# A change to a kernel

A Trainium2 kernel in raw Bass. Each change is traced through the code before it is run; then its result is given, and at the end why.

## The inputs

From the reference program:

~~~python
kernel_name = 'mk_hybrid_d1_jaxref_r8_20dd0f'
~~~

The reference program's inputs, by name, type and shape:

~~~text
L0_attn_a_x: float32 [16, 256, 128]
L0_attn_a_Wq: float32 [128, 128]
L0_attn_a_bq: float32 [128]
L0_attn_a_Wk: float32 [128, 128]
L0_attn_a_bk: float32 [128]
L0_attn_a_Wv: float32 [128, 128]
L0_attn_a_bv: float32 [128]
L0_attn_a_Wo: float32 [128, 128]
L0_attn_a_bo: float32 [128]
L0_attn_b_c_attn_w: float32 [128, 384]
L0_attn_b_c_attn_b: float32 [384]
L0_attn_b_c_proj_w: float32 [128, 128]
L0_attn_b_c_proj_b: float32 [128]
L0_ffn_gate_w: float32 [64, 128]
L0_ffn_gate_bias: float32 [64]
L0_ffn_Wg: float32 [64, 88, 128]
L0_ffn_Wu: float32 [64, 88, 128]
L0_ffn_Wd: float32 [64, 128, 88]
L0_ffn_Sg: float32 [176, 128]
L0_ffn_Su: float32 [176, 128]
L0_ffn_Sd: float32 [128, 176]
~~~

## The kernel

This version passes the check below. Parts that the changes do not touch are left out, as marked.

~~~python
from contextlib import ExitStack
import numpy as np
import concourse.bass as bass
from concourse import mybir
F32 = mybir.dt.float32
F32R = mybir.dt.float32r
F16 = mybir.dt.float16
BF16 = mybir.dt.bfloat16
I32 = mybir.dt.int32
ACT = mybir.ActivationFunctionType
ALU = mybir.AluOpType
AX = mybir.AxisListType
P = 128
D = 128
BATCH, SEQ = 16, 256
TOKENS = BATCH * SEQ
TILE = 512
NTILES = TOKENS // TILE
# ... lines 19 to 21 left out
EXPERTS, INNER = 64, 88
GROUPS, GSIZE, TOP_GROUPS = 8, 8, 4
ROUTED = EXPERTS * INNER
SHARED = 2 * INNER
SHARED_UNITS = 2
# ... lines 27 to 31 left out
PAIRS = NSUBS // 2
U32 = mybir.dt.uint32
RUN = 4
TAIL = 2 * P
HALF = P // 2
SLOTS = 5
LOCAL = 304
LOCAL_PAD = 320
TILE_RUNS = 32
MTILES = 368
MGROUPS = MTILES // 4
DUMP = MTILES * TILE_RUNS
# ... lines 44 to 47 left out
UNITS = SHARED_UNITS * NTILES
EARLY = 8
UNIT = 8
XS, WS, HS, TS = 64.0, 16.0, 16.0, 64.0
GUW = 4 * INNER
YS = 16.0
ROUND = 12582912.0
FAR = 1024
# ... lines 56 to 106 left out
def layernorm(nc, g, tag, logits, ins=None, masks=False):
    with ExitStack() as ctx:
        def sb(n, s, d=F32): return ctx.enter_context(nc.sbuf_tensor(f"{tag}_{n}", s, d))
# ... lines 110 to 115 left out
        centred, squared, var_ready, log_ready, rstd_ready, normed, hi_ready, lo_ready = (
# ... lines 117 to 206 left out
        def _(dve):
            if first:
                dve.wait_ge(flow_hi, 1)
                dve.scalar_tensor_tensor(w16[:, 1, :], g.wqkv_a[:], WS, w16[:, 0, :], ALU.mult, ALU.subtract).then_inc(flow_lo, 1)
            for n in range(NTILES + 1):
# ... lines 212 to 221 left out
                if n < NTILES:
                    dve.wait_ge(rstd_ready, n + 1)
                    dve.wait_ge(centred, n + 1)
                    if n >= 3:
                        dve.wait_ge(hi_ready, n - 2)
                        dve.wait_ge(lo_ready, n - 2)
                    dve.tensor_tensor(xn[:, n % 3, :], centre[n % C], rstd[:, n % 2, :], ALU.mult).then_inc(normed, 1)
                if n >= 1:
# ... lines 230 to 233 left out
                    dve.scalar_tensor_tensor(g.xl[:, at], xn[:, m % 3, :], XS, g.xh[:, at], ALU.mult, ALU.subtract).then_inc(lo_ready, 1)
            if first:
                dve.wait_ge(bias_sum, 1)
                dve.tensor_tensor(g.bo_sum[:], g.bank[5][:, 0:1], g.bo_b[:], ALU.add).then_inc(weights_lo, 1)
        @block.gpsimd
        def _(pool):
            steps = [0]
            def then(ins):
                steps[0] += 1
                ins.then_inc(made, 1)
                pool.wait_ge(made, steps[0])
            for m in range(NTILES):
# ... lines 246 to 252 left out
                pool.tensor_scalar(g.xh[:, m * TILE:(m + 1) * TILE], xn[:, m % 3, :], XS, None, ALU.mult).then_inc(hi_ready, 1)
def routing(nc, g, tag):
    with ExitStack() as ctx:
        def sb(n, s, d=F32): return ctx.enter_context(nc.sbuf_tensor(f"{tag}_{n}", s, d))
# ... lines 257 to 270 left out
        need = sb("need", [P, GROUPS])
        top8 = sb("top8", [P, NSUBS, 8])
# ... lines 273 to 289 stand in the diff
        def _(act):
            for k in range(4):
                act.activation(scores[:, k * 512:(k + 1) * 512], g.bank[4 + k], ACT.Sigmoid,
                               scale=1.0 / (XS * WS)).then_inc(scored, 1)
            def turned_rows(k):
                act.wait_ge(turned, k + 1)
                act.activation(g.xw[:, 4 * k:4 * k + 4, :].rearrange("p b c -> p (b c)"), g.bank[k % 2].bitcast(F16),
                               ACT.Copy).then_inc(copied, 1)
# ... lines 298 to 313 stand in the diff
                for k in range(PAIRS // 2):
                    q = half * PAIRS // 2 + k
                    act.activation(g.place[:, q, :], ps_rank[:, k, :], ACT.Identity, bias=start4[:, q:q + 1]).then_inc(place_ready, 1)
            for u in range(UNITS):
# ... lines 318 to 345 stand in the diff
            def link(ins):
                steps[0] += 1
                ins.then_inc(chain, 1)
                dve.wait_ge(chain, steps[0])
# ... lines 350 to 356 stand in the diff
            c3 = choice[:].rearrange("p (s e) -> p s e", e=EXPERTS)
# ... lines 358 to 383 left out
            link(dve.tensor_tensor(beat4, by4[:, :, 1, :].unsqueeze(2).to_broadcast(shape),
# ... lines 385 to 391 stand in the diff
            link(dve.tensor_tensor(beat2, by2[:, :, 1, :].unsqueeze(2).to_broadcast(shape),
                                   by2[:, :, 0, :].unsqueeze(3).to_broadcast(shape), ALU.is_gt))
            for k in range(2):
                link(dve.tensor_tensor(a2[:, :, 0, :], a2[:, :, 0, :], beat2[:, :, :, k], ALU.add))
                link(dve.tensor_tensor(a2[:, :, 1, :], a2[:, :, 1, :], beat2[:, :, k, :], ALU.subtract))
# ... lines 397 to 399 left out
            link(dve.tensor_tensor(a1[:, :, 0], a1[:, :, 0], beat1, ALU.add))
# ... lines 401 to 406 stand in the diff
                link(dve.tensor_tensor(by_group[:, groups, :], by_group[:, groups, :],
                                       chosen[:, groups].unsqueeze(2).to_broadcast([P, n, GSIZE]), ALU.mult))
                blocks = range(half * PAIRS, (half + 1) * PAIRS)
# ... lines 410 to 441 stand in the diff
                if k >= 2:
                    pe.wait_ge(copied, k - 1)
                out = g.bank[k % 2].bitcast(F16)
# ... lines 445 to 449 left out
            def gate(u):
                v, c = divmod(u, SHARED_UNITS)
                x = slice(v * TILE, (v + 1) * TILE)
                if u < 2:
                    pe.wait_ge(scored, 2 * u + 2)
                for ps, a, free in ((ps_gate[u % 2], 0, silu_done), (ps_up[u % 2], 2 * INNER, up_copied)):
                    if u >= 2:
                        pe.wait_ge(free, u - 1)
                    w_hi, w_lo = g.sgu[:, c, a:a + INNER], g.sgu[:, c, a + INNER:a + 2 * INNER]
                    pe.matmul(ps[0:INNER, :], w_hi, g.xh[:, x], start=True, stop=False)
                    pe.matmul(ps[0:INNER, :], w_hi, g.xl[:, x], start=False, stop=False)
                    m = pe.matmul(ps[0:INNER, :], w_lo, g.xh[:, x], start=False, stop=True)
# ... lines 462 to 475 stand in the diff
                    q = half * PAIRS // 2 + k
                    m = pe.matmul(ps_count[:, q:q + 1], picked[:, q * P:(q + 1) * P], g.ones16[:, 0:1], start=True, stop=True)
                return m
            def rank(half):
# ... lines 480 to 486 stand in the diff
                m.then_inc(ranked, 1)
# ... lines 488 to 507 stand in the diff
        sem = g.sems(tag)
        N = NSUBS * EXPERTS
        scores, picked, runs, before, ends = g.scores, g.picked, g.runs, g.before, g.ends
# ... lines 511 to 516 stand in the diff
        both, first, used = (summed[:, k, :] for k in range(3))
# ... lines 518 to 529 left out
        latest = sb("latest", [P, CHUNKS, TILE_RUNS])
# ... lines 531 to 542 stand in the diff
        hi, lo = (halves[:, h, :, :].rearrange("p q m -> p (q m)") for h in range(2))
        ps_z = [g.bank[0][:, 0:LOCAL], g.bank[5][:, 0:LOCAL]]
        ps_rows = [g.psum[:, 512:1536], g.psum[:, 1536:2560]]
        small = g.bank[6]
# ... lines 547 to 550 left out
        ps_found = g.bank[7][:, 0:PAIRS * 8].rearrange("p (q h c two) -> p q h c two", h=2, c=2, two=2)
        ps_table = g.bank[7][:, P:P + CHUNKS * 2 * NSUBS]
        ps_origin = g.bank[7][:, 384:384 + CHUNKS * TILE_RUNS]
        ps_wT = g.bank[7].bitcast(F16)
        K = SLOTS * PAIRS
        SMALL_PRODUCT, TILE0_PRODUCT, PASSED_PRODUCT, TABLE_PRODUCT, FOUND_PRODUCT, ORIGIN_PRODUCT = range(1, 7)
        block = ctx.enter_context(nc.Block())
        @block.sync
# ... lines 559 to 565 stand in the diff
                else:
                    for h in range(2):
                        at = (2 * q + h) * LOCAL_PAD + TAIL
                        sp.dma_start(g.x_table[at:at + HALF, :], sent[h * HALF:(h + 1) * HALF, c, :]).then_inc(written[c], 16)
            for c in range(4):
                sp.wait_ge(written[c], 16 * PAIRS)
            sp.wait_ge(written[4], 32 * PAIRS)
        @block.tensor
# ... lines 574 to 593 stand in the diff
                            m = pe.matmul(ps_rows[k % 2][:, at], pick[:, b % 4, j, c * P:(c + 1) * P], g.xw[:, b, :],
                                          start=True, stop=True)
                        else:
                            for h in range(2):
                                a = b - 1 + h
                                m = pe.matmul(ps_rows[k % 2][h * HALF:(h + 1) * HALF, at], pick[:, a % 4, j, TAIL:LOCAL_PAD],
                                              g.xw[:, a, :], start=True, stop=True)
                    m.then_inc(rows_ready, 1)
            def weights_turned(r):
                h, u = divmod(r, 2)
                if h == 0:
                    pe.wait_ge(hi_ready, 1)
                else:
                    pe.wait_ge(lo_ready, 1)
                if r == 0:
                    pe.wait_ge(origin_ready, 1)
                    pe.wait_ge(looked, 1)
                else:
                    pe.wait_ge(wT_copied, r)
                for k in range(8):
                    m = pe.transpose(ps_wT[:, k * P:(k + 1) * P], halves[:, h, 8 * u + k, :], g.ident16[:])
                m.then_inc(wT_ready, 1)
            def aside(b):
                if b == 1:
                    pe.wait_ge(tiles_ready, 1)
                    pe.matmul(ps_tile0, g.earlier[:], tiles[:], start=True, stop=True).then_inc(product_ready, 1)
                elif b == 4:
                    pe.wait_ge(passed_ready, 1)
                    pe.matmul(ps_passed, g.ones16[0:EXPERTS, 0:1], passed[:], start=True, stop=True).then_inc(product_ready, 1)
                elif b == 8:
# ... lines 624 to 629 left out
                    m.then_inc(product_ready, 1)
                elif b == 12:
                    pe.wait_ge(parts_ready, 1)
                    pe.wait_ge(table_copied, 1)
                    pe.wait_ge(owner_ready, PAIRS - EARLY)
                    for q in range(PAIRS):
                        for c in range(2):
                            pe.matmul(ps_found[:, q, :, c, :], g.owner[:, q, c * P:(c + 1) * P], parts[:, q, :, :], start=True, stop=True)
                    for q in range(PAIRS):
                        for h in range(2):
                            half = slice(h * EXPERTS, (h + 1) * EXPERTS)
                            m = pe.matmul(ps_tail[half, q, :], g.owner[half, q, TAIL:LOCAL_PAD], parts[half, q, h, :], start=True, stop=True)
                    m.then_inc(product_ready, 1)
                elif b == 22:
# ... lines 644 to 647 left out
                                          latest[:, k, :], g.ident[:].rearrange("p (s i) -> p i s", i=4)[:, i, :], start=True, stop=True)
# ... lines 649 to 663 stand in the diff
            def weights_taken(r):
                h, u = divmod(r, 2)
                act.wait_ge(wT_ready, r + 1)
                if r == 0:
                    act.wait_ge(lo_ready, 1)
# ... lines 669 to 674 stand in the diff
                act.activation(sent[:, c, :], ps_rows[k % 2], ACT.Copy).then_inc(sent_act, 1)
                if k == 40:
                    act.wait_ge(weighed, 1)
                    act.activation(hi, scores[:], ACT.Copy).then_inc(hi_ready, 1)
# ... lines 679 to 682 left out
        def _(pool):
            pool.iota(spot_i[:], pattern=[[TILE_RUNS * P, CHUNKS], [1, TILE_RUNS]], base=0, channel_multiplier=TILE_RUNS).then_inc(spot_ready, 1)
            pool.tensor_tensor(scores[:], picked[:], scores[:], ALU.mult).then_inc(masked, 1)
# ... lines 686 to 691 stand in the diff
            for k in range(CHUNKS):
                pool.wait_ge(compared, k + 1)
                pool.tensor_tensor(seen[:], seen[:], table[:, k, 1, :].unsqueeze(1).to_broadcast(shape), ALU.mult).then_inc(seen_ready, 1)
            pool.wait_ge(hi_ready, 1)
            pool.tensor_tensor(lo, scores[:], hi, ALU.subtract).then_inc(lo_ready, 1)
        @block.vector
        def _(dve):
            steps = [0]
            def link(ins):
                steps[0] += 1
                ins.then_inc(chain, 1)
                dve.wait_ge(chain, steps[0])
# ... lines 704 to 719 stand in the diff
                    link(dve.tensor_copy(summed[:], ps_summed))
# ... lines 721 to 723 left out
                    dve.tensor_scalar(tiles[:], tiles[:], ROUND, None, ALU.subtract).then_inc(tiles_ready, 1)
                elif b == 1:
                    link(dve.tensor_tensor(base[:], upto[:], both, ALU.subtract))
                    link(dve.tensor_tensor(base[:], first, base[:], ALU.add))
                    link(dve.tensor_tensor(over[:], g.local_run[:, 4:5].to_broadcast([P, PAIRS]), used, ALU.is_ge))
                    link(dve.tensor_scalar(over[:], over[:], 65536.0, g.local_run[:, 4:5], ALU.mult, ALU.add))
                elif b == 2:
                    dve.wait_ge(tiles_ready, 1)
                    dve.wait_ge(product_ready, TILE0_PRODUCT)
                    dve.tensor_copy(tile0[:], ps_tile0)
                    link(dve.tensor_tensor(tile1[:], ps_tile0, tiles[:], ALU.add))
                    dve.tensor_scalar(passed[:], g.ramp[0:EXPERTS, :], tile1[0:EXPERTS, 0:1], None, ALU.is_ge).then_inc(passed_ready, 1)
# ... lines 736 to 754 left out
                elif b == 6:
                    dve.wait_ge(product_ready, PASSED_PRODUCT)
# ... lines 757 to 771 left out
                elif b == 9:
                    dve.wait_ge(product_ready, TABLE_PRODUCT)
                    dve.tensor_copy(table[:].rearrange("p k w b -> p (k w b)"), ps_table).then_inc(table_copied, 1)
                elif b == 13:
                    dve.wait_ge(product_ready, FOUND_PRODUCT)
# ... lines 777 to 782 left out
                    dve.tensor_tensor(g.row[:, :, 4], tail[:], g.spare_run[:], ALU.min).then_inc(looked, 1)
# ... lines 784 to 787 left out
                if b in (14, 15, 17):
                    k = {14: 0, 15: 1, 17: 2}[b]
                    if k == 0:
                        dve.wait_ge(table_copied, 1)
                        dve.wait_ge(spot_ready, 2)
                    else:
                        dve.wait_ge(latest_made, k)
                    dve.tensor_tensor(seen[:], spot[:, k, :].unsqueeze(2).to_broadcast(seen_shape),
                                      table[:, k, 0, :].unsqueeze(1).to_broadcast(seen_shape), ALU.is_ge).then_inc(compared, 1)
                if b == 20:
                    dve.wait_ge(latest_made, CHUNKS)
                    dve.wait_ge(spot_ready, 2)
                    link(dve.tensor_tensor(latest[:], latest[:], spot[:], ALU.add))
                    dve.tensor_scalar(latest[:], latest[:], SHIFT, 0.0, ALU.subtract, ALU.max).then_inc(latest_ready, 1)
                elif b == 23:
                    dve.wait_ge(product_ready, ORIGIN_PRODUCT)
                    dve.tensor_scalar(g.origin[:], ps_origin, float(SENT_ROWS - 1), None, ALU.min).then_inc(origin_ready, 1)
            for j in range(RUN):
                i = dve.memset(nth4[:, j:j + 1], float(j))
# ... lines 807 to 813 left out
            link(dve.memset(ofs[:, MTILES:], 0.0))
# ... lines 815 to 822 stand in the diff
        def sb(n, s, d=F32): return ctx.enter_context(nc.sbuf_tensor(f"{tag}_{n}", s, d))
        sem = g.sems(tag)
        xg = [sb(f"xg{k}", [P, RUN * 2 * D], F16) for k in range(4)]
        xT = [sb(f"xT{k}", [P, 2, P, RUN], F16) for k in range(3)]
        h = [sb(f"h{k}", [INNER, TILE]) for k in range(3)]
        hh = [sb(f"hh{k}", [INNER, TILE], F16) for k in range(3)]
        hl = [sb(f"hl{k}", [INNER, TILE], F16) for k in range(3)]
        y = [sb(f"y{k}", [P, 4, 2, D], F16) for k in range(4)]
        ps_T, ps_gate, ps_up, ps_out = ([g.bank[2 * k], g.bank[2 * k + 1]] for k in range(4))
        (turned, xT_ready, gate_done, up_done, silu_done, h_ready, hh_ready, hl_ready, down_done, y_ready) = (
            sem(n) for n in ("turned", "xT_ready", "gate_done", "up_done", "silu_done", "h_ready", "hh_ready",
                             "hl_ready", "down_done", "y_ready"))
# ... lines 835 to 840 left out
        def _(sp):
            for s in range(G):
                sp.wait_ge(y_ready, s + 1)
                rows = g.y_table[s * P:(s + 1) * P, :].rearrange("(i r) (j d) -> (r j) i d", r=TILE_RUNS, d=2 * D)
                sp.dma_start(rows, y[s % 4][:].rearrange("p i h d -> p i (h d)")).then_inc(stored[s % 4], 16)
# ... lines 846 to 978 left out
def combine(nc, g, tag, out_dram):
    with ExitStack() as ctx:
        def sb(n, s, d=F32): return ctx.enter_context(nc.sbuf_tensor(f"{tag}_{n}", s, d))
        sem = g.sems(tag)
        rows = sb("rows", [P, 3, 2, RUN, 2, D], F16)
# ... lines 984 to 990 left out
        tail_made, block_made, tail_copied, block_copied, tail_back, block_back, tail_summed, summed, added, stored, unit_made = (
# ... lines 992 to 1012 left out
        def _(pe):
            def tables(out, n, b, at, half):
                own = g.owner[half, b // 2, at]
# ... lines 1016 to 1109 left out
        if out_dram is not None:
            @block.sync
            def _(sp):
                for n in range(NTILES):
                    at = slice(n * TILE, (n + 1) * TILE)
                    sp.wait_ge(added, NSUB * (n + 1))
                    sp.dma_start(out_dram[:, at], g.x_res[:, at]).then_inc(stored, 16)
                sp.wait_ge(stored, 16 * NTILES)
def flow_attention(nc, g, ins, tag):
    with ExitStack() as ctx:
        def sb(n, s, d=F32): return ctx.enter_context(nc.sbuf_tensor(f"{tag}_{n}", s, d))
# ... lines 1121 to 1139 left out
        ps_v, ps_cs = g.bank[2], g.bank[7][:, 0:4 * HEADS]
        ps_kv = [g.psum[:, 1536:2560], g.psum[:, 2560:3584]]
        ps_oT = ps_proj = g.bank[7]
        (qkv_ready, qk_ready, qke_ready, v_copied, cum_ready, dots_ready, flow_ready, fcum_ready, cons_ready, cs_ready,
         alloc_ready, alloc_scaled, ccum_ready, comp_ready, vs_ready, qs_ready, kv_ready, kvcum_ready, mixed, o_ready, oT_ready, oT_copied,
         proj_ready, added, chain, made) = (sem(n) for n in (
             "qkv_ready", "qk_ready", "qke_ready", "v_copied", "cum_ready", "dots_ready", "flow_ready", "fcum_ready",
             "cons_ready", "cs_ready", "alloc_ready", "alloc_scaled", "ccum_ready", "comp_ready", "vs_ready", "qs_ready", "kv_ready",
             "kvcum_ready", "mixed", "o_ready", "oT_ready", "oT_copied", "proj_ready", "added", "chain", "made"))
        N = NTILES
        PER = EXPERTS // NTILES
        COLS = PER * INNER
# ... lines 1152 to 1158 stand in the diff
        block = ctx.enter_context(nc.Block())
        def by_expert(ap):
            return ap.rearrange("p (e c) -> p e c", c=INNER)
        def cols(s):
            t, b = s // 2, s % 2
            return slice(b * SEQ + t * P, b * SEQ + (t + 1) * P)
        @block.sync
# ... lines 1166 to 1172 stand in the diff
                sp.dma_start(w_stage[0][:], ins["wg"][:, i * COLS:(i + 1) * COLS]).then_inc(w_loaded, 16)
                sp.dma_start(w_stage[1][:], ins["wu"][:, i * COLS:(i + 1) * COLS]).then_inc(w_loaded, 16)
                sp.dma_start(d_stage[:], ins["wd"][i * COLS:(i + 1) * COLS, :].rearrange("(e p) d -> p e d", p=INNER)).then_inc(w_loaded, 16)
            sp.wait_ge(cleared, 1)
            for k in range(PAIRS):
                rows = slice(DUMP + k * P, DUMP + (k + 1) * P)
                sp.dma_start(g.y_table[rows, :], zero[:]).then_inc(zeroed, 16)
            sp.wait_ge(zeroed, 16 * PAIRS)
        @block.tensor
        def _(pe):
# ... lines 1183 to 1216 left out
            for i in range(N + 2):
                j, done = i - 1, i - 2
                if done >= 0:
                    pe.wait_ge(o_ready, 4 * done + 4)
                    pe.wait_ge(comp_ready, min(i, N))
                    if done >= 1:
                        pe.wait_ge(added, done)
# ... lines 1224 to 1241 left out
                if i < N:
                    pe.wait_ge(cs_ready, i + 1)
                    if done >= 0:
                        pe.wait_ge(added, done + 1)
# ... lines 1246 to 1251 left out
        def _(act):
            def take(i):
# ... lines 1254 to 1256 left out
                act.activation(qk[:, i % 2, :, :].rearrange("p s d -> p (s d)"), ps_qk, ACT.Sigmoid, scale=1.0 / (XS * WS)).then_inc(qk_ready, 1)
                act.activation(v[:, i % 2, :, :].rearrange("p s d -> p (s d)"), ps_v, ACT.Copy, scale=1.0 / (XS * WS)).then_inc(v_copied, 1)
                act.wait_ge(qk_ready, i + 1)
                for a, b in ((0, D), (D, 0)):
                    m = act.activation(qke[:, :, a:a + D], qk[:, i % 2, :, b:b + D], ACT.Identity, bias=eps[:, 0:1])
# ... lines 1262 to 1273 stand in the diff
                    act.wait_ge(oT_ready, done + 1)
                    if done >= 1:
                        act.wait_ge(proj_ready, done)
                    act.activation(oT[:], ps_oT, ACT.Copy).then_inc(oT_copied, 1)
                if i < N:
# ... lines 1279 to 1291 left out
                    act.activation(d_stage[:], d_stage[:], ACT.Copy, scale=WS).then_inc(w_scaled, 1)
# ... lines 1293 to 1295 left out
                    act.activation(g.wd[0][:, i * PER:(i + 1) * PER, :], d_stage[:], ACT.Copy).then_inc(w_hi, 1)
        @block.vector
        def _(dve):
            steps = [0]
            def link(ins):
                steps[0] += 1
                ins.then_inc(chain, 1)
                dve.wait_ge(chain, steps[0])
# ... lines 1304 to 1323 left out
            for i in range(N + 2):
# ... lines 1325 to 1346 left out
                if done >= 0:
                    dve.wait_ge(proj_ready, done + 1)
                    x = g.x_res[:, done * TILE:(done + 1) * TILE]
                    dve.scalar_tensor_tensor(x, ps_proj, g.bo_a[:, 0:1], x, ALU.add, ALU.add).then_inc(added, 1)
# ... lines 1351 to 1377 left out
        def _(pool):
# ... lines 1379 to 1387 left out
            for i in range(N):
# ... lines 1389 to 1406 left out
                if i == 0:
                    pool.wait_ge(s_hi, 1)
                    for k in range(2):
# ... lines 1410 to 1416 stand in the diff
                                       g.gu[2 * k][:, i * PER:(i + 1) * PER, :], ALU.subtract).then_inc(w_lo, 1)
                pool.tensor_tensor(g.wd[1][:, i * PER:(i + 1) * PER, :], d_stage[:],
                                   g.wd[0][:, i * PER:(i + 1) * PER, :], ALU.subtract).then_inc(w_lo, 1)
KEYS = 64.0
AREA = 3 * P
def softmax_attention(nc, g, tag):
    with ExitStack() as ctx:
        def sb(n, s, d=F32): return ctx.enter_context(nc.sbuf_tensor(f"{tag}_{n}", s, d))
        sem = g.sems(tag)
        q_st, k_st = sb("q_st", [P, 4, QUADS, SEQ], F16), sb("k_st", [P, 4, QUADS, SEQ], F16)
        plain = sb("plain", [P, 2, TILE])
# ... lines 1428 to 1448 left out
        B = BATCH
        UNITS = 4 * B
        SLOTS = UNITS + 8 + 2 + 8
# ... lines 1452 to 1561 left out
        def _(pe):
# ... lines 1563 to 1604 left out
            for k in range(SLOTS):
                for half in range(2):
# ... lines 1607 to 1623 left out
                    for t in range(2):
                        if first:
                            for n in range(2):
                                i = 2 * half + n
                                rows = slice(32 * i, 32 * i + 24)
                                m = pe.matmul(out[:, n, 2 * t * P:(2 * t + 1) * P], q_st[rows, b % 4, h, span(t)],
                                              k_st[rows, b % 4, h, span(t)], start=False, stop=(t == 1))
                        if second:
                            for n in range(2):
                                i = 2 * (1 - half) + n
                                rows = slice(32 * i, 32 * i + 25)
                                m2 = pe.matmul(out2[:, n, t * SEQ:SEQ + t * P], k_st[rows, b2 % 4, h2, span(t)],
                                               q_st[rows, b2 % 4, h2, t * P:SEQ], start=True, stop=True)
                    if first:
                        for n in range(2):
                            i = 2 * half + n
                            rows = slice(32 * i, 32 * i + 24)
# ... lines 1641 to 1663 left out
        def _(act):
            act.wait_ge(cleared, 5)
            def work(job):
                kind, n = job[0], job[1]
                if kind == "raw":
# ... lines 1669 to 1671 left out
                    act.activation(plain[:, job[2], :], ps_x, ACT.Identity, bias=g.bqk[:, job[2]:job[2] + 1],
                                   scale=1.0 / (XS * WS)).then_inc(qk_plain, 1)
                elif kind == "value":
# ... lines 1675 to 1677 left out
                    act.activation(vv[:, n % 2, :, :, 0:HD], ps_x.rearrange("p (s h d) -> p s h d", s=4, d=HD), ACT.Copy,
                                   scale=1.0 / (XS * WS)).then_inc(v_ready, 1)
# ... lines 1680 to 1706 left out
        def _(dve):
# ... lines 1708 to 1736 left out
            for k in range(SLOTS):
                for half in range(2):
                    if k < UNITS:
# ... lines 1740 to 1748 left out
                        if h == 3 and half == 1:
# ... lines 1750 to 1753 left out
                            rows = maxrows[:, b % 2, :, :, :].rearrange("p t h (i r) -> p t (h i) r", r=32)
# ... lines 1755 to 1758 left out
def setup(nc, g, ins, tag, first):
    with ExitStack() as ctx:
# ... lines 1761 to 1768 left out
        def _(sp):
# ... lines 1770 to 1777 left out
            for row in (0, 32):
                sp.dma_start(g.bias[row:row + 1, :], ins["bqkv_a"]).then_inc(bias_loaded, 16)
# ... lines 1780 to 1783 left out
        def _(pool):
            k = [0]
            def then(ins):
                k[0] += 1
                ins.then_inc(made, 1)
# ... lines 1789 to 1806 left out
        def _(dve):
# ... lines 1808 to 1810 left out
            dve.scalar_tensor_tensor(g.gate16[:, 1, :], g.gate_wT[:], WS, g.gate16[:, 0, :], ALU.mult, ALU.subtract).then_inc(gate_lo, 1)
        @block.scalar
        def _(act):
            act.wait_ge(loaded, 16 * loads[0])
            act.activation(g.gate16[:, 0, :], g.gate_wT[:], ACT.Copy, scale=WS).then_inc(gate_hi, 1)
def build(nc, ins, outT):
    with ExitStack() as ctx:
# ... lines 1818 to 1826 left out
        def sb(n, s, d=F32): return ctx.enter_context(nc.sbuf_tensor(n, s, d))
        g.psum = ctx.enter_context(nc.psum_tensor("psum", [P, 8 * 512], F32))
        g.bank = [g.psum[:, k * 512:(k + 1) * 512] for k in range(8)]
# ... lines 1830 to 1837 left out
        g.ramp, g.minus4 = sb("ramp", [P, MTILES], F16), sb("minus4", [P, LOCAL_PAD], F16)
# ... lines 1839 to 1845 stand in the diff
        def constants(c2, tag):
# ... lines 1847 to 1927 left out
def kernel(**inputs):
# ... lines 1929 to 1931 left out
    arrays, ins = {}, {}
    for name, a in lay_out(inputs).items():
        arrays[f"in_{name}_dram"] = a
        ins[name] = nc.dram_tensor(f"in_{name}_dram", a.shape, mybir.dt.from_np(a.dtype), kind="ExternalInput").ap()
# ... lines 1936 to 1939 left out
~~~

## The check

Each version is built for the chip and then run in the instruction-level simulator with its race detector on. The run must end, and the outputs must be finite and agree with the reference within bounds. A version can fail by a data race, a semaphore race, a deadlock, NaN or inf, wrong values, a read of memory that it has not written, or a refusal by the build. The simulator fills memory that was never written with NaN and refuses most reads of bytes that still belong to an earlier tile.

## Change 1, to the kernel above

~~~diff
--- before.py
+++ after.py
@@ -273,17 +273,15 @@
         start4 = sb("start4", [P, PAIRS])
         silu = [sb(f"silu{k}", [INNER, TILE]) for k in range(3)]
         up = [sb(f"up{k}", [INNER, TILE]) for k in range(3)]
-        hh = [sb(f"hh{k}", [INNER, TILE], F16) for k in range(2)]
-        hl = [u[:].bitcast(F16)[:, 0:TILE] for u in up]
         (scored, chain, turned, copied, picked_ready, ranked, counted, runs_ready, before_ready, start_ready, place_ready,
-         gate_up, silu_done, up_copied, h_ready, hh_ready, hl_ready, down_done, added) = (
+         gate_up, silu_done, up_copied, h_ready, down_done, added) = (
              sem(n) for n in ("scored", "chain", "turned", "copied", "picked_ready", "ranked", "counted", "runs_ready",
                               "before_ready", "start_ready", "place_ready", "gate_up", "silu_done", "up_copied", "h_ready",
-                              "hh_ready", "hl_ready", "down_done", "added"))
+                              "down_done", "added"))
         by_group = choice[:].rearrange("p (n e) -> p n e", e=GSIZE)
         ps_rank = g.psum[:, 0:1024].rearrange("p (q t) -> p q t", t=P)
-        ps_count, ps_before = g.bank[2][:, 0:PAIRS], g.bank[2][:, PAIRS:2 * PAIRS]
-        ps_down = g.bank[3]
+        ps_count, ps_before = g.bank[0][:, 0:PAIRS], g.bank[1][:, 0:PAIRS]
+        ps_down = g.bank[2:4]
         ps_gate, ps_up = (g.bank[4], g.bank[6]), (g.bank[5], g.bank[7])
         block = ctx.enter_context(nc.Block())
         @block.scalar
@@ -298,16 +296,11 @@
             def taken(u):
                 act.wait_ge(gate_up, u + 1)
                 if u >= 3:
-                    act.wait_ge(hl_ready, u - 2)
+                    act.wait_ge(down_done, u - 2)
                 act.activation(silu[u % 3][:], ps_gate[u % 2][0:INNER, :], ACT.Silu, scale=1.0 / (XS * WS)).then_inc(silu_done, 1)
                 if u >= 3:
-                    act.wait_ge(down_done, u - 2)
-                act.activation(up[u % 3][:], ps_up[u % 2][0:INNER, :], ACT.Copy, scale=HS / (XS * WS)).then_inc(up_copied, 1)
-            def rounded(u):
-                act.wait_ge(h_ready, u + 1)
-                if u >= 2:
-                    act.wait_ge(down_done, u - 1)
-                act.activation(hh[u % 2][:], silu[u % 3][:], ACT.Copy).then_inc(hh_ready, 1)
+                    act.wait_ge(h_ready, u - 2)
+                act.activation(up[u % 3][:], ps_up[u % 2][0:INNER, :], ACT.Copy, scale=1.0 / (XS * WS)).then_inc(up_copied, 1)
             def placed(half):
                 act.wait_ge(ranked, half + 1)
                 act.wait_ge(start_ready, 1)
@@ -318,28 +311,14 @@
                 if u < 8:
                     turned_rows(u)
                 taken(u)
-                if u >= 1:
-                    rounded(u - 1)
-                if u == 11:
-                    placed(0)
-                if u == 13:
-                    placed(1)
-            rounded(UNITS - 1)
+            placed(0)
+            placed(1)
         @block.gpsimd
         def _(pool):
-            def gated(u):
+            for u in range(UNITS):
                 pool.wait_ge(silu_done, u + 1)
                 pool.wait_ge(up_copied, u + 1)
                 pool.tensor_tensor(silu[u % 3][:], silu[u % 3][:], up[u % 3][:], ALU.mult).then_inc(h_ready, 1)
-            def low(u):
-                pool.wait_ge(h_ready, u + 1)
-                pool.wait_ge(hh_ready, u + 1)
-                pool.tensor_tensor(hl[u % 3], silu[u % 3][:], hh[u % 2][:], ALU.subtract).then_inc(hl_ready, 1)
-            for u in range(UNITS):
-                gated(u)
-                if u >= 1:
-                    low(u - 1)
-            low(UNITS - 1)
         @block.vector
         def _(dve):
             steps = [0]
@@ -350,7 +329,7 @@
             def add(v):
                 dve.wait_ge(down_done, SHARED_UNITS * (v + 1))
                 x = g.x_res[:, v * TILE:(v + 1) * TILE]
-                dve.scalar_tensor_tensor(x, ps_down, 1.0 / (WS * HS), x, ALU.mult, ALU.add).then_inc(added, 1)
+                dve.tensor_tensor(x, ps_down[v % 2], x, ALU.add).then_inc(added, 1)
             for k in range(GROUPS):
                 i = dve.memset(need[:, k:k + 1], TOP_GROUPS - 0.5 - (4 * (k // 4) + 2 * (k // 2 % 2) + k % 2))
             link(i)
@@ -385,7 +364,6 @@
                                    by4[:, :, 0, :].unsqueeze(3).to_broadcast(shape), ALU.is_gt))
             link(dve.tensor_reduce(a4[:, :, 0, :], beat4, AX.X, ALU.add))
             link(dve.tensor_reduce(a4[:, :, 1, :], beat4.rearrange("p s a b -> p s b a"), AX.X, ALU.add, negate=True))
-            add(0)
             by2 = gscore[:].rearrange("p (n h k) -> p n h k", h=2, k=2)
             a2 = ahead[:].rearrange("p (n h k) -> p n h k", h=2, k=2)
             shape = [P, NSUBS * 2, 2, 2]
@@ -401,6 +379,7 @@
             link(dve.tensor_tensor(a1[:, :, 1], a1[:, :, 1], beat1, ALU.subtract))
             link(dve.tensor_tensor(chosen[:].rearrange("p (s k) -> p s k", k=GROUPS), ahead[:].rearrange("p (s k) -> p s k", k=GROUPS),
                                    need[:].unsqueeze(1).to_broadcast([P, NSUBS, GROUPS]), ALU.is_lt))
+            add(0)
             n = NG // 2
             for half, cols in enumerate((FIRST, SECOND)):
                 groups = slice(half * n, (half + 1) * n)
@@ -410,32 +389,29 @@
                 for k in blocks:
                     i = dve.max(top8[:, k, :], choice[:, k * EXPERTS:(k + 1) * EXPERTS])
                 link(i)
-                add(2 * half + 1)
                 for k in blocks:
                     e = slice(k * EXPERTS, (k + 1) * EXPERTS)
                     i = dve.match_replace(work[:, e], top8[:, k, :], choice[:, e], NEG)
                 link(i)
                 dve.tensor_scalar(picked[:, cols], work[:, cols], NEG / 2, None, ALU.is_lt).then_inc(picked_ready, 1)
-                if half == 0:
-                    add(2)
+                add(half + 1)
             dve.wait_ge(counted, 1)
             link(dve.tensor_scalar(g.runs[:], ps_count, 1.0 / RUN, 0.5 - 0.5 / RUN, ALU.mult, ALU.add))
             link(dve.tensor_scalar(g.runs[:], g.runs[:], ROUND, None, ALU.add))
             dve.tensor_scalar(g.runs[:], g.runs[:], ROUND, None, ALU.subtract).then_inc(runs_ready, 1)
-            add(4)
+            add(3)
             dve.wait_ge(runs_ready, 1)
             dve.wait_ge(before_ready, 1)
-            dve.tensor_scalar(start4[:], ps_before, float(RUN), -float(FAR), ALU.mult, ALU.add).then_inc(start_ready, 1)
+            dve.tensor_scalar(start4[:], ps_before, float(RUN), -float(FAR), ALU.mult, ALU.add)
             dve.tensor_copy(g.before[:], ps_before)
-            link(dve.tensor_tensor(g.ends[:], ps_before, g.runs[:], ALU.add))
+            dve.tensor_tensor(g.ends[:], ps_before, g.runs[:], ALU.add).then_inc(start_ready, 1)
+            dve.wait_ge(start_ready, 1)
             for q in range(EARLY):
                 own = g.owner[:, q, :]
                 link(dve.tensor_scalar(own, g.ramp[:, 0:LOCAL_PAD], g.before[:, q:q + 1], None, ALU.is_ge))
                 dve.scalar_tensor_tensor(own, g.ramp[:, 0:LOCAL_PAD], g.ends[:, q:q + 1], own, ALU.is_lt, ALU.mult)
-                if q == 3:
-                    add(5)
-            add(6)
-            add(7)
+                if q % 2:
+                    add(4 + q // 2)
         @block.tensor
         def _(pe):
             def turn(k):
@@ -462,14 +438,11 @@
                 m.then_inc(gate_up, 1)
             def down(u):
                 c = u % SHARED_UNITS
-                pe.wait_ge(hl_ready, u + 1)
-                pe.wait_ge(hh_ready, u + 1)
-                if c == 0 and u >= 2:
-                    pe.wait_ge(added, u // SHARED_UNITS)
-                w_hi, w_lo = g.sd[:, c, 0:D], g.sd[:, c, D:2 * D]
-                pe.matmul(ps_down, w_hi, hh[u % 2][:], start=(c == 0), stop=False)
-                pe.matmul(ps_down, w_hi, hl[u % 3], start=False, stop=False)
-                pe.matmul(ps_down, w_lo, hh[u % 2][:], start=False, stop=(c == SHARED_UNITS - 1)).then_inc(down_done, 1)
+                pe.wait_ge(h_ready, u + 1)
+                v = u // SHARED_UNITS
+                if c == 0 and v >= 2:
+                    pe.wait_ge(added, v - 1)
+                pe.matmul(ps_down[v % 2], g.sd[:, c, :], silu[u % 3][:], start=(c == 0), stop=(c == SHARED_UNITS - 1)).then_inc(down_done, 1)
             def count(half):
                 pe.wait_ge(picked_ready, half + 1)
                 for k in range(PAIRS // 2):
@@ -480,7 +453,7 @@
                 if half:
                     pe.wait_ge(place_ready, PAIRS // 2)
                 else:
-                    pe.wait_ge(copied, 8)
+                    pe.wait_ge(start_ready, 1)
                 for k in range(PAIRS // 2):
                     q = half * PAIRS // 2 + k
                     m = pe.matmul(ps_rank[:, k, :], picked[:, q * P:(q + 1) * P], g.tri16[:], start=True, stop=True)
@@ -488,20 +461,21 @@
             for u in range(UNITS):
                 if u < 8:
                     turn(u)
-                if u == 10:
+                if u == 12:
+                    pe.wait_ge(copied, 8)
                     count(0)
-                    rank(0)
+                if u == 14:
                     count(1).then_inc(counted, 1)
-                if u == 11:
+                if u == 15:
                     pe.wait_ge(runs_ready, 1)
                     pe.matmul(ps_before, g.earlier[:], g.runs[:], start=True, stop=True).then_inc(before_ready, 1)
-                if u == 14:
-                    rank(1)
                 gate(u)
                 if u >= 2:
                     down(u - 2)
+            rank(0)
             down(UNITS - 2)
             down(UNITS - 1)
+            rank(1)
 def dispatch(nc, g, tag):
     with ExitStack() as ctx:
         def sb(n, s, d=F32): return ctx.enter_context(nc.sbuf_tensor(f"{tag}_{n}", s, d))
@@ -511,6 +485,7 @@
         pick = sb("pick", [P, 4, RUN, LOCAL_PAD], F16)
         sent = sb("sent", [P, SLOTS, RUN * 2 * D], F16)
         nth4 = sb("nth4", [P, RUN])
+        until = [sb(f"until{k}", [P, LOCAL_PAD], F16) for k in range(2)]
         halves = sb("halves", [P, 2, PAIRS, P], F16)
         upto, base, delta, block64 = (sb(n, [P, PAIRS]) for n in ("upto", "base", "delta", "block64"))
         summed = sb("summed", [P, 3, PAIRS])
@@ -531,12 +506,12 @@
         (offsets_ready, pick_ready, rows_ready, sent_act, padded, chain, tiles_ready,
          owner_ready, parts_ready, passed_ready, table_parts, table_copied, seen_ready,
          latest_made, latest_ready, origin_ready, masked, total_ready, weighed, hi_ready, lo_ready, wT_ready, wT_copied,
-         spot_ready, looked, compared, product_ready) = (
+         spot_ready, looked, compared, product_ready, sent_dve, bounds_ready) = (
              sem(n) for n in ("offsets_ready", "pick_ready", "rows_ready", "sent_act", "padded", "chain",
                               "tiles_ready", "owner_ready", "parts_ready", "passed_ready",
                               "table_parts", "table_copied", "seen_ready",
                               "latest_made", "latest_ready", "origin_ready", "masked", "total_ready", "weighed", "hi_ready",
-                              "lo_ready", "wT_ready", "wT_copied", "spot_ready", "looked", "compared", "product_ready"))
+                              "lo_ready", "wT_ready", "wT_copied", "spot_ready", "looked", "compared", "product_ready", "sent_dve", "bounds_ready"))
         written = [sem(f"written{k}") for k in range(SLOTS)]
         seen_shape = [P, TILE_RUNS, NSUBS]
         w3 = scores[:].rearrange("p (s e) -> p s e", e=EXPERTS)
@@ -559,7 +534,10 @@
         def _(sp):
             for k in range(K):
                 q, c = divmod(k, SLOTS)
-                sp.wait_ge(sent_act, k + 1)
+                if c == 4 and q % 2:
+                    sp.wait_ge(sent_dve, q // 2 + 1)
+                else:
+                    sp.wait_ge(sent_act, k + 1 - q // 2)
                 if c < 4:
                     at = (2 * q + c // 2) * LOCAL_PAD + c % 2 * P
                     sp.dma_start(g.x_table[at:at + P, :], sent[:, c, :]).then_inc(written[c], 16)
@@ -574,20 +552,23 @@
         def _(pe):
             def offsets(b):
                 half = slice((b % 2) * EXPERTS, (b % 2 + 1) * EXPERTS)
-                if b >= 2:
-                    pe.wait_ge(pick_ready, b - 1)
                 if b >= 2 * EARLY:
                     pe.wait_ge(owner_ready, b // 2 - EARLY + 1)
                 pe.matmul(ps_z[b % 2], g.place[half, b // 2, :], g.owner[half, b // 2, 0:LOCAL], start=True, stop=False)
                 pe.matmul(ps_z[b % 2], g.ones16[half, :], g.minus4[half, 0:LOCAL], start=False, stop=True).then_inc(offsets_ready, 1)
+            def copied(k):
+                q, c = divmod(k, SLOTS)
+                if c == 4 and q % 2:
+                    pe.wait_ge(sent_dve, q // 2 + 1)
+                else:
+                    pe.wait_ge(sent_act, k + 1 - q // 2)
             def rows(b):
-                pe.wait_ge(pick_ready, b + 1)
                 if b == 0:
                     pe.wait_ge(padded, 1)
                 for c in range(2 + b % 2):
                     k = SLOTS * (b // 2) + 2 * (b % 2) + c
                     if k >= 2:
-                        pe.wait_ge(sent_act, k - 1)
+                        copied(k - 2)
                     for j in range(RUN):
                         at = slice(j * 2 * D, (j + 1) * 2 * D)
                         if c < 2:
@@ -649,15 +630,16 @@
                     m.then_inc(product_ready, 1)
                 elif b in (25, 27, 29, 31):
                     weights_turned((b - 25) // 2)
+            offsets(0)
+            offsets(1)
             pe.matmul(ps_both, g.same_expert[:], runs[:], start=True, stop=True)
             pe.matmul(ps_first, g.first_half[:], runs[:], start=True, stop=True)
             pe.matmul(ps_used, g.same_half[:], runs[:], start=True, stop=True).then_inc(product_ready, 1)
-            offsets(0)
-            offsets(1)
             for b in range(NSUBS):
-                rows(b)
+                pe.wait_ge(pick_ready, b + 1)
                 if b + 2 < NSUBS:
                     offsets(b + 2)
+                rows(b)
                 aside(b)
         @block.scalar
         def _(act):
@@ -669,6 +651,8 @@
                 act.activation((g.w_hi, g.w_lo)[h][:, 8 * u:8 * u + 8, :].rearrange("p q t -> p (q t)"), ps_wT, ACT.Copy).then_inc(wT_copied, 1)
             for k in range(K):
                 q, c = divmod(k, SLOTS)
+                if c == 4 and q % 2:
+                    continue
                 act.wait_ge(rows_ready, k + 1)
                 if q >= 1:
                     act.wait_ge(written[c], (16 if c < 4 else 32) * q)
@@ -686,6 +670,15 @@
             pool.wait_ge(spot_ready, 1)
             pool.tensor_copy(spot[:], spot_i[:]).then_inc(spot_ready, 1)
             pool.wait_ge(spot_ready, 2)
+            for q in range(EARLY, PAIRS):
+                k = q - EARLY
+                at = g.owner[:, q, :]
+                pool.tensor_scalar(at, g.ramp[:, 0:LOCAL_PAD], before[:, q:q + 1], None, ALU.is_ge)
+                pool.tensor_scalar(until[k % 2][:], g.ramp[:, 0:LOCAL_PAD], ends[:, q:q + 1], None, ALU.is_lt).then_inc(bounds_ready, 1)
+                pool.wait_ge(bounds_ready, k + 1)
+                pool.tensor_tensor(at, at, until[k % 2][:], ALU.mult).then_inc(owner_ready, 1)
+                if k >= 1:
+                    pool.wait_ge(owner_ready, k)
             pool.wait_ge(total_ready, 1)
             pool.tensor_tensor(w3, w3, total[:].unsqueeze(2).to_broadcast([P, NSUBS, EXPERTS]), ALU.mult).then_inc(weighed, 1)
             shape = [P, TILE_RUNS, NSUBS]
@@ -704,16 +697,18 @@
             def rounded(out):
                 link(dve.tensor_scalar(out, out, ROUND, None, ALU.add))
                 link(dve.tensor_scalar(out, out, ROUND, None, ALU.subtract))
-            def own(q):
-                at = g.owner[:, q, :]
-                link(dve.tensor_scalar(at, g.ramp[:, 0:LOCAL_PAD], before[:, q:q + 1], None, ALU.is_ge))
-                dve.scalar_tensor_tensor(at, g.ramp[:, 0:LOCAL_PAD], ends[:, q:q + 1], at, ALU.is_lt, ALU.mult).then_inc(owner_ready, 1)
             def choose(b):
                 dve.wait_ge(offsets_ready, b + 1)
                 if b >= 4:
                     dve.wait_ge(rows_ready, SLOTS * (b // 2 - 1))
                 dve.tensor_tensor(pick[:, b % 4, :, 0:LOCAL], ps_z[b % 2].unsqueeze(1).to_broadcast([P, RUN, LOCAL]),
                                   nth4[:].unsqueeze(2).to_broadcast([P, RUN, LOCAL]), ALU.is_equal).then_inc(pick_ready, 1)
+            def tail_sent(q):
+                k = SLOTS * q + 4
+                dve.wait_ge(rows_ready, k + 1)
+                if q >= 1:
+                    dve.wait_ge(written[4], 32 * q)
+                dve.tensor_copy(sent[:, 4, :], ps_rows[k % 2]).then_inc(sent_dve, 1)
             def aside(b):
                 if b == 0:
                     dve.wait_ge(product_ready, SMALL_PRODUCT)
@@ -815,8 +810,8 @@
             for b in range(NSUBS):
                 if b + 2 < NSUBS:
                     choose(b + 2)
-                if b < PAIRS - EARLY:
-                    own(EARLY + b)
+                if b % 4 == 3:
+                    tail_sent(b // 2)
                 aside(b)
 def experts(nc, g, tag):
     with ExitStack() as ctx:
@@ -1152,7 +1147,6 @@
         w_stage = [sb("wg_stage", [P, COLS]), sb("wu_stage", [P, COLS])]
         d_stage = sb("wd_stage", [INNER, PER, D])
         s_stage = sb("s_stage", [P, 2, SHARED])
-        sd_stage = sb("sd_stage", [INNER, SHARED_UNITS, D])
         zero = sb("zero", [P, RUN * 2 * D], F16)
         w_loaded, w_scaled, w_hi, w_lo, s_loaded, s_scaled, s_hi, zeroed, cleared = (
             sem(n) for n in ("w_loaded", "w_scaled", "w_hi", "w_lo", "s_loaded", "s_scaled", "s_hi", "zeroed", "cleared"))
@@ -1166,7 +1160,7 @@
         def _(sp):
             sp.dma_start(s_stage[:, 0, :], ins["wg"][:, ROUTED:]).then_inc(s_loaded, 16)
             sp.dma_start(s_stage[:, 1, :], ins["wu"][:, ROUTED:]).then_inc(s_loaded, 16)
-            sp.dma_start(sd_stage[:], ins["wd"][ROUTED:, :].rearrange("(e p) d -> p e d", p=INNER)).then_inc(s_loaded, 16)
+            sp.dma_start(g.sd[:], ins["wd"][ROUTED:, :].rearrange("(e p) d -> p e d", p=INNER)).then_inc(s_loaded, 16)
             for i in range(N):
                 if i >= 1:
                     sp.wait_ge(w_lo, 3 * i)
@@ -1262,12 +1256,11 @@
                 m.then_inc(qke_ready, 1)
             take(0)
             act.wait_ge(s_loaded, 48)
-            act.activation(s_stage[:], s_stage[:], ACT.Copy, scale=WS)
-            act.activation(sd_stage[:], sd_stage[:], ACT.Copy, scale=WS).then_inc(s_scaled, 1)
+            act.activation(s_stage[:], s_stage[:], ACT.Copy, scale=WS).then_inc(s_scaled, 1)
             act.wait_ge(s_scaled, 1)
             for k in range(2):
-                act.activation(g.sgu[:, :, 2 * k * INNER:(2 * k + 1) * INNER], by_expert(s_stage[:, k, :]), ACT.Copy)
-            act.activation(g.sd[:, :, 0:D], sd_stage[:], ACT.Copy).then_inc(s_hi, 1)
+                m = act.activation(g.sgu[:, :, 2 * k * INNER:(2 * k + 1) * INNER], by_expert(s_stage[:, k, :]), ACT.Copy)
+            m.then_inc(s_hi, 1)
             for i in range(N + 2):
                 done = i - 2
                 if done >= 0:
@@ -1410,7 +1403,6 @@
                         a = 2 * k * INNER
                         pool.tensor_tensor(g.sgu[:, :, a + INNER:a + 2 * INNER], by_expert(s_stage[:, k, :]),
                                            g.sgu[:, :, a:a + INNER], ALU.subtract)
-                    pool.tensor_tensor(g.sd[:, :, D:2 * D], sd_stage[:], g.sd[:, :, 0:D], ALU.subtract)
                 pool.wait_ge(w_hi, i + 1)
                 for k in range(2):
                     pool.tensor_tensor(g.gu[2 * k + 1][:, i * PER:(i + 1) * PER, :], by_expert(w_stage[k][:]),
@@ -1839,7 +1831,7 @@
         g.local_run, g.spare_run = sb("local_run", [P, SLOTS]), sb("spare_run", [P, PAIRS])
         g.gu = [sb(f"gu{k}", [P, EXPERTS, INNER], F16) for k in range(4)]
         g.wd = [sb(f"wd{k}", [INNER, EXPERTS, D], F16) for k in range(2)]
-        g.sgu, g.sd = sb("sgu", [P, SHARED_UNITS, GUW], F16), sb("sd", [INNER, SHARED_UNITS, 2 * D], F16)
+        g.sgu, g.sd = sb("sgu", [P, SHARED_UNITS, GUW], F16), sb("sd", [INNER, SHARED_UNITS, D])
         g.x_table = nc.dram_tensor("x_table", [SENT_ROWS, RUN * 2 * D], F16, kind="Internal").ap()
         g.y_table = nc.dram_tensor("y_table", [RUN_ROWS, RUN * 2 * D], F16, kind="Internal").ap()
         g.qk_dram = nc.dram_tensor("qk_scratch", [2, 2, QUADS, P, TILE], F16, kind="Internal").ap()
~~~

### Trace

1. The hunks, in order:
 - Routing declarations: `hh`, `hl` and their semaphores go. `ps_count` moves to bank 0, `ps_before` to bank 1, and `ps_down` becomes banks 2 and 3.
 - Routing ScalarE: `taken` has new waits and a new `up` scale, `rounded` goes, and `placed` moves behind the loop.
 - Routing GpSimd: one multiply per unit remains, with `h_ready`.
 - Routing VectorE: `add` is a plain add on `ps_down[v % 2]`, and the `add` calls are moved. `start_ready` sits on the `g.ends` write.
 - Routing TensorE: `down` is one fp32 matmul. `rank(0)` waits `start_ready`. `count(0)` is at u=12, `count(1)` at u=14, `ps_before` at u=15, and the ranks follow the loop.
 - Dispatch: `until`, `sent_dve` and `bounds_ready` are new. Odd tail copies go to VectorE, late `g.owner` rows go to GpSimd, and `offsets` moves ahead of `rows`.
 - Flow attention and build: `sd_stage` goes, and `g.sd` is fp32, loaded directly.

2. Sizes and scales. TOKENS = 4096, NTILES = 8, UNITS = 16, and NSUBS = 32 with 128-token blocks, so PAIRS = 16. The old `down` result carried WS*HS. The new `up` uses `1.0 / (XS * WS)` and `g.sd` is unscaled, so a plain add is right. `g.sd` was 2*256*2 = 1024 bytes and is now 2*128*4 = 1024 bytes. The down operands are both fp32 on 88 partitions with a 512-column output, one bank, within the limit the Trainium skill's PSUM page gives.

3. Who fills `g.sd`? The sync DMA raises `s_loaded`, and `act.wait_ge(s_loaded, 48)` covers all three loads, so the data has landed before that block ends.

4. Reuse of `silu` and `up`. At u=3 ScalarE rewrites `silu[0]` after `act.wait_ge(down_done, 1)`, which is down(0), its last reader. `up[0]` is rewritten after `act.wait_ge(h_ready, 1)`, the GpSimd multiply of unit 0. At u=15 the waits are 13 and 13, for unit 12. Both close.

5. Banks 0 and 1 in routing. `count(0)` comes after `pe.wait_ge(copied, 8)`, so no turned rows are still being read there. `ps_before` is written to bank 1 after `runs_ready`. `rank(0)` overwrites both banks only after `start_ready`, now on the last of three VectorE readers, and VectorE's queue is strict FIFO. This closes.

6. Do the moved counts still fit the chain through `added`? The VectorE order after the change is:
 - `add(0)`, before the half loop, waits `down_done` 2.
 - half 0: `picked_ready` to 1, then `add(half + 1)` = add(1), which waits `down_done` 4.
 - half 1: `picked_ready` to 2, then add(2), which waits `down_done` 6.
 - `dve.wait_ge(counted, 1)`.
 - the `g.runs` operations, then `add(3)`.
 - the wait on `before_ready`, then `start_ready`, then add(4) to add(7) in the owner loop.
 So `added` is exactly 3 when VectorE reaches the wait on `counted`.

7. TensorE by hand, from `if c == 0 and v >= 2: pe.wait_ge(added, v - 1)`:
 - loop u=2: down(0), v=0, no wait.
 - loop u=6: down(4), v=2, `added` >= 1, which is add(0). add(0) needs `down_done` 2, already issued.
 - loop u=8: down(6), v=3, `added` >= 2, which is add(1). It needs `down_done` 4, from down(3) at u=5.
 - loop u=10: down(8), v=4, `added` >= 3, which is add(2). It needs `down_done` 6, from down(5) at u=7.
 - loop u=12: `count(0)`, which waits `picked_ready` 1 and is met. Then gate(12), then down(10): c=0, v=5, so `added` >= 4.
 The fourth increment comes only from add(3).

8. Can add(3) run before down(10)? Its own `down_done` need is 8, met by down(7) at u=9. But it stands behind `dve.wait_ge(counted, 1)` in VectorE's program. The only increment is `count(1).then_inc(counted, 1)` under `if u == 14:`. TensorE must pass down(10) in loop u=12 before it reaches u=14. TensorE therefore waits for `added` 4, VectorE waits for `counted` 1, and each signal is behind the other's wait.

9. Could another increment open the cycle? `added` rises in `add` alone, once per call. The earlier set of calls, 0, 1, 2, 3, 4, 5, 6, 7, is fully accounted for by printed lines, and the new set is the same eight with the positions above. No left-out line holds a ninth call. In the earlier version both counts were issued at u=10, before down(8), so `counted` was signalled ahead of every TensorE wait on a later add. The TensorE queue may pull weight loads ahead of matmuls, but matmuls stay in program order and its sequencer wait blocks what follows, so `count(1)` cannot jump the wait.

10. Effect on the rest of routing: ScalarE's taken(13) waits `gate_up` 14, from gate(13), which is never issued. GpSimd stops behind it. All engines of the block stall.

11. Dispatch owner rows, k=0 to 7. The GpSimd bounds pair is closed by `pool.wait_ge(bounds_ready, k + 1)`: each Q7 core runs its own share in order, so completion of the second op on all cores covers the first. `until[0]` is rewritten at k=2 after the k=1 trip waited `owner_ready` 1, which is the trip that read it. At k=7 the total is 8, equal to `PAIRS - EARLY`.

12. Dispatch sends. K = 80. Odd q with c=4 goes to VectorE. For q=1, k=9 waits `sent_dve` 1. For k=10, q=2, the ScalarE count is 10+1-1 = 10: k values 0 to 8 plus 10 make 10 sends. This agrees. `sent[:, 4, :]` for q=1 waits `written[4]` 32, the two DMAs of q=0. For b=3, `tail_sent(1)` waits `rows_ready` 10, from rows(3), which needs `pick_ready` 4. choose(3) ran at b=1, so there is no cycle there.

13. Dispatch offsets. `offsets(b + 2)` writes `ps_z[b % 2]` after `pe.wait_ge(pick_ready, b + 1)`, the reader of that bank. This closes.

14. Weighing: the dispatch changes traced close, and so do the scaling and the buffer reuse. The routing cycle between `added` >= 4 (TensorE, loop u=12) and `counted` >= 1 (VectorE) does not depend on timing and is met before dispatch begins. The forecast is a deadlock in routing.

Verdict before the run: it deadlocks (chance of passing: 2 in 100).

### Result

The version deadlocked.

~~~text
DeadlockException: Deadlock detected!
simulate(): machine quiescent with 44 timeline(s) still parked — deadlock:
  core 0 I-2330: parked on SemWait { wait: SyncWait { sync_type: semaphore, id: 177, ant_name: Some("moe1_route_gate_up"), wait_mode: sem_ge_imm, wait_value: Some(14), wait_reg: None }, receive_overhead_ns: 4 }
  core 0 I-2406: parked on SemWait { wait: SyncWait { sync_type: semaphore, id: 178, ant_name: Some("moe1_route_silu_done"), wait_mode: sem_ge_imm, wait_value: Some(14), wait_reg: None }, receive_overhead_ns: 8 }
  core 0 I-2561: parked on SemWait { wait: SyncWait { sync_type: semaphore, id: 172, ant_name: Some("moe1_route_counted"), wait_mode: sem_ge_imm, wait_value: Some(1), wait_reg: None }, receive_overhead_ns: 7 }
  core 0 I-2815: parked on SemWait { wait: SyncWait { sync_type: semaphore, id: 182, ant_name: Some("moe1_route_added"), wait_mode: sem_ge_imm, wait_value: Some(4), wait_reg: None }, receive_overhead_ns: 29 }
[cut]
~~~

## Trying a fix

Steps 7 and 8 found it: `counted` 1 is VectorE's wait, `added` 4 is TensorE's, `gate_up` 14 ScalarE's, `silu_done` 14 GpSimd's. The same slip follows: `down(12)` at u=14 needs `added` 5, but `add(4)` follows `before_ready`, signalled at u=15. Both adds must precede those waits.

~~~diff
--- before.py
+++ after.py
@@ -396,9 +396,10 @@
                 dve.tensor_scalar(picked[:, cols], work[:, cols], NEG / 2, None, ALU.is_lt).then_inc(picked_ready, 1)
                 add(half + 1)
+            add(3)
             dve.wait_ge(counted, 1)
             link(dve.tensor_scalar(g.runs[:], ps_count, 1.0 / RUN, 0.5 - 0.5 / RUN, ALU.mult, ALU.add))
             link(dve.tensor_scalar(g.runs[:], g.runs[:], ROUND, None, ALU.add))
             dve.tensor_scalar(g.runs[:], g.runs[:], ROUND, None, ALU.subtract).then_inc(runs_ready, 1)
-            add(3)
+            add(4)
             dve.wait_ge(runs_ready, 1)
             dve.wait_ge(before_ready, 1)
@@ -411,5 +412,5 @@
                 link(dve.tensor_scalar(own, g.ramp[:, 0:LOCAL_PAD], g.before[:, q:q + 1], None, ALU.is_ge))
                 dve.scalar_tensor_tensor(own, g.ramp[:, 0:LOCAL_PAD], g.ends[:, q:q + 1], own, ALU.is_lt, ALU.mult)
-                if q % 2:
+                if q >= 3 and q % 2:
                     add(4 + q // 2)
         @block.tensor
~~~

`add(3)` needs `down_done` 8, issued at u=9, and `add(4)` needs 10, issued at u=11, and stands behind `counted` 1, which `count(1)` raises at u=14 ahead of `down(12)`, so neither add depends on a TensorE instruction behind the wait it opens. The owner loop keeps adds 5, 6 and 7; `add(5)` opens `down(14)` after `rank(0)`. All eight adds still run once, in order. No space is added. The remaining risk is a fault in dispatch that the early stop hid, which its traced counts make unlikely. Chance of passing: 85 in 100.

The patched version passed the check.

The run confirms that the three edits together clear the deadlock and that dispatch completes; no edit was tested alone, and the patched version was not run on a chip. The patch cures the fault. It gives up two late positions: adds 3 and 4 now precede the two waits. "Both adds must precede those waits" is too strong: TensorE could instead issue `count(1)` ahead of `down(10)` and `ps_before` ahead of `down(12)`.

## Why change 1 failed

A wait in one in-order engine must not stand ahead of the signal that lets the other engine raise its count. The rule is in the code's waits. Before the change, `count(1)` stood at u=10 with `add(3)` ahead of the `counted` wait, and the `ps_before` matmul stood at u=11 with `add(4)` ahead of the `before_ready` wait. A chip would hang as well (not run): the Trainium skill's page on debugging hangs names unsatisfiable semaphore waits as a cause.

The trace in hindsight. The forecast was right, and by the real cause. Steps 7 and 8 decided it, and they hold. The trace stopped at the first cycle and did not name the second one, at `down(12)`, which step 6's order of adds already contained. Step 11's "which is the trip that read it" is loosely worded: `until[0]` is read by the k=0 multiply, the one that raises `owner_ready` to 1. Step 9 rests partly on left-out lines ("No left-out line holds a ninth call"); the parked wait for `added` 4 settles that doubt as far as the stall goes. Step 10 is confirmed by the parked waits on `gate_up` and `silu_done`. The first run stopped in routing and so did not test the dispatch steps 11 to 13; the patched version ran through dispatch and passed, which agrees with them.

To carry over. When a change moves waits or signals in in-order engines, list for each counted wait which call gives its last increment, and check that no wait of the other engine ahead of that call depends, directly or through a third engine, on a later instruction of the first. Go on through the list after the first cycle is found.
